# A change to a kernel

A Trainium2 kernel in raw Bass. Each change is traced through the code before it is run; then its result is given, and at the end why.

## The inputs

The reference program's inputs, by name, type and shape:

~~~text
x: float32 [12500, 256]
src: int32 [200000]
dst: int32 [200000]
L0_gnn_eps: float32 [1]
L0_gnn_W1: float32 [256, 512]
L0_gnn_b1: float32 [512]
L0_gnn_W2: float32 [512, 256]
L0_gnn_b2: float32 [256]
L0_gnn_gamma: float32 [256]
L0_gnn_beta: float32 [256]
L0_ffn_gate_w: float32 [256, 8]
L0_ffn_gate_b: float32 [8]
L0_ffn_w1: float32 [8, 256, 1024]
L0_ffn_b1: float32 [8, 1024]
L0_ffn_w2: float32 [8, 1024, 256]
L0_ffn_b2: float32 [8, 256]
~~~

## The kernel

This version passes the check below. Parts that the changes do not touch are left out, as marked.

~~~python
import itertools
import math
from contextlib import ExitStack
from dataclasses import dataclass
import numpy as np
import concourse.bass as bass
from concourse import mybir
ALU = mybir.AluOpType
ACT = mybir.ActivationFunctionType
AX = mybir.AxisListType
RMAX = bass.bass_isa.ReduceOp.max
F32 = mybir.dt.float32
F16 = mybir.dt.float16
I32 = mybir.dt.int32
P = 128
N = 12500
D = 256
NE = 200000
NX = 8
F = 1024
CAP = -(-5 * N // (4 * NX))
DK = D // P
H1 = 2 * D
H1C = H1 // P
FC = F // P
QT = 4
QN = QT * P
NQ = -(-N // QN)
# ... lines 29 to 33 left out
RG = 3
UNIT_TILES = ((24, 24, 24, 24, 16, 16, 16), (14, 14, 12, 12, 12), (12,) * 4, (10,) * 4, (11, 11, 10))
GROUPS = ((96, 4), (168, 2), (328, 1))
NU = len(UNIT_TILES)
# ... lines 38 to 56 left out
HI = 98
KEY = HI * TW
OH = KEY + P
CW = P + 8
XK = 4
SLOTS = QN * -(-CAP // QN)
SG = SLOTS // QN
ROW = D + 12
R5 = 5
X_SCALE, W_SCALE, MID_SCALE = 2.0 ** 10, 2.0 ** 8, 2.0 ** 4
# ... lines 67 to 70 left out
MIX = 4
PIECES = 2
# ... lines 73 to 82 left out
SPREAD = {n + 1: u for n, (u, i) in MIXED.items() if i == MIX - 1}
# ... lines 84 to 107 left out
def walk(engine, stages, count, ring):
    def step(s):
        for stage, lag in stages:
            if 0 <= s - lag < count:
                stage(s - lag, (s - lag) % ring, (s - lag) // ring)
    for s in range(ring):
        step(s)
    with engine.Fori(1, count // ring - 1) as it:
        for j in range(ring):
            for stage, lag in stages:
                stage(it * ring + j - lag, (j - lag) % ring, it if j >= lag else it - 1)
    for s in range(count - ring, count + max(lag for _, lag in stages)):
        step(s)
def wait_count(engine, sem, value, register, step=1):
    if isinstance(value, int):
        engine.wait_ge(sem, value)
    else:
        engine.wait_ge(sem, register)
        engine.reg_add(register, register, step)
def counter(engine, name, start):
    register = engine.alloc_register(name)
    engine.reg_mov(register, start)
    return register
def at(q, n=1):
    return bass.ds(q * n, n)
def kernel_program(nc, x, src, dst, src_tail, dst_tail, eps, W1, b1, W2, b2, gamma, beta, gate_w, gate_b,
                   w1, xb1, w2, xb2, out):
    table = nc.dram_tensor("table", (P, NB, 2 * D), F16, kind="Internal").ap()
    rows_of = nc.dram_tensor("rows_of", (P, EP), I32, kind="Internal").ap()
    targets = nc.dram_tensor("targets", (P, EP), I32, kind="Internal").ap()
    buf = nc.dram_tensor("slot_rows", (NX * SLOTS, ROW), F32, kind="Internal").ap()
    with ExitStack() as whole:
        def keep(name, shape, dt):
# ... lines 141 to 158 stand in the diff
                words, cols = halves.lend(I32, NG), halves.lend(I32, HG)
                plan = Plan(
                    cold=lend("cold", [P, NG * GT], F32), key=lend("key", [P, HT], F32), low=lend("low", [P, HT], F32),
                    words=words, cols=cols,
                    unit=lend("unit", [P, NU], I32), least=lend("least", [P, NG], F32),
                    above=lend("above", [P, NG], F32), below=lend("below", [P, NG], F32),
# ... lines 165 to 171 stand in the diff
                b2s = lend("b2s", [P, DK], F32)
                with ExitStack() as signals:
                    norm = stage_norm(nc, signals, x, src, dst, src_tail, dst_tail, eps, b1, b2, gamma, beta, table,
                                      rows_of, targets, ident, epsc, nodes, plan, halves, w1f, w2f, W1s, W2s, b1s, b2s,
# ... lines 176 to 186 stand in the diff
    node1: object
    ones: object
# ... lines 189 to 198 stand in the diff
        size = math.prod(shape) * (2 if dt == F16 else 4) // 4
        part = self.edge[:, self.taken:self.taken + size]
        self.taken += size
        assert self.taken <= 4 * DK * F
        names = "abcd"[:len(shape)]
        return part.bitcast(dt).rearrange(f"p ({' '.join(names)}) -> p {' '.join(names)}",
                                          **dict(zip(names, shape)))
# ... lines 206 to 236 left out
def flat32(tensor):
    return tensor[:, :, :].rearrange("p a b -> p (a b)")
def stage_norm(nc, signals, x, src, dst, src_tail, dst_tail, eps, b1, b2, gamma, beta, table, rows_of, targets,
               ident, epsc, nodes, plan, halves, w1f, w2f, W1s, W2s, b1s, b2s, gam, bet):
    with ExitStack() as ctx:
        def sb(name, shape, dt):
            return ctx.enter_context(nc.sbuf_tensor(name, shape, dt))
        def sem(name):
            return signals.enter_context(nc.semaphore(name))
        xin = flat32(plan.counts).bitcast(F32)[:, 0:R5 * QT * D].rearrange("p (r t d) -> p r t d", r=R5, t=QT)
# ... lines 247 to 250 left out
        st = halves.lend(F32, R5, QT, 6)
        mv = halves.lend(F32, R5, QT, 2)
        sd = halves.lend(F32, R5, QT)
# ... lines 254 to 280 left out
        s_x = [sem(f"n_x{j}") for j in range(R5)]
        s_tab = [sem(f"n_tab{j}") for j in range(R5)]
        s_pad, s_src, s_dst, s_w, s_eps = sem("n_pad"), sem("n_src"), sem("n_dst"), sem("n_w"), sem("n_eps_in")
        s_self, s_epsc, s_const, s_id = sem("n_self"), sem("n_epsc"), sem("n_const"), sem("n_id")
        s_stat, s_var, s_std, s_rst, s_xn = sem("n_stat"), sem("n_var"), sem("n_std"), sem("n_rst"), sem("n_xn")
        s_hi, s_lo = sem("n_hi"), sem("n_lo")
        s_ends, s_most, s_rng, s_rows, s_kept = sem("n_ends_s"), sem("n_most_s"), sem("n_rng"), sem("n_rows"), sem("n_kept")
# ... lines 288 to 290 left out
        def norm_sync(sp):
            def load(q, j, rnd):
                if not (isinstance(rnd, int) and rnd == 0):
                    sp.wait_ge(s_xn, q - R5 + 1)
                if isinstance(q, int) and q == NQ - 1:
                    sp.dma_start(xin[:, j, 0, :], x[q * QN:q * QN + P, :]).then_inc(s_x[j], 16)
                    sp.dma_start(xin[0:N - q * QN - P, j, 1, :], x[q * QN + P:N, :]).then_inc(s_x[j], 16)
                else:
                    sp.dma_start(xin[:, j, :, :],
                                 x[at(q, QN), :].rearrange("(t p) d -> p t d", p=P)).then_inc(s_x[j], 16)
            def store(q, j, rnd):
                sp.wait_ge(s_lo, q + 1)
                sp.dma_start(table[:, at(q, QT), :], pair[:, j, :, :]).then_inc(s_tab[j], 16)
# ... lines 304 to 376 left out
        def norm_vector(dve):
# ... lines 378 to 508 left out
            def columns():
# ... lines 510 to 524 left out
            walk(dve, [(stat, 0), (norm, 1), (low, 2), (ranges, 0)], NQ, R5)
            windows()
            words()
            columns()
            dve.wait_ge(s_rng, link[0])
# ... lines 530 to 536 stand in the diff
        def psum(name, shape, dt):
            return ctx.enter_context(nc.psum_tensor(name, shape, dt))
        def sem(name):
            return ctx.enter_context(nc.semaphore(name))
# ... lines 541 to 547 left out
        part = flat32(w1f).bitcast(F16)[:, 0:2 * XK * 2 * D].rearrange("p (r k d) -> p r k d", r=2, k=XK)
        tall = flat32(w2f).bitcast(F16)[:, 0:OR * OH].rearrange("p (r c) -> p r c", r=OR)
        ranges_of = flat32(w1f).bitcast(I32)[:, EP:EP + NP]
        counts = plan.counts
# ... lines 552 to 556 left out
        fixed = Fixed(zero[:, ends[0]:ends[1]], zero[:, ends[1]:ends[2]], zero[:, ends[2]:ends[3]].bitcast(F16),
# ... lines 558 to 571 left out
        s_w = sem("e_w")
# ... lines 573 to 576 left out
        s_hot, s_rel, s_sum, s_add, s_flush = sem("e_hot_s"), sem("e_rel_s"), sem("e_sum"), sem("e_add"), sem("e_flush")
# ... lines 578 to 582 left out
        s_part, s_used = [sem(f"e_part{h}") for h in range(2)], sem("e_used")
# ... lines 584 to 597 left out
        def tiles_at(n, r):
            tiles = TILES.get(n, ())
            parts = (0, 0, 1, 2) if n in SPREAD or n == 0 else (0, 1, 2, 3)
# ... lines 601 to 612 left out
        with nc.Block() as block:
            @block.sync
            def _(sp):
# ... lines 616 to 621 left out
                sp.wait_ge(norm.s_plan, 1)
                with sp.If(general_rounds(sp) > 0):
                    with sp.Fori(0, general_rounds(sp)) as g:
                        sp.wait_ge(s_pfree, g + 1)
                        sp.dma_start(some[:, 0, :], rows_of[:, at(g, PT)]).then_inc(s_pin, 16)
                        sp.dma_start(some[:, 1, :], targets[:, at(g, PT)]).then_inc(s_pin, 16)
                def clear(n):
                    sp.dma_start(buf[at(n, P * ZR), :].rearrange("(p r) d -> p (r d)", p=P), zero[:, :]).then_inc(s_zeroed, 16)
                def piece(number):
                    k, width = piece_columns(number)
                    sp.wait_ge(s_used, number + 1)
                    sp.dma_start(part[:, number % 2, 0:width, :], table[:, k:k + width, :]).then_inc(s_part[number % 2], 16)
                sp.wait_ge(s_zero, 1)
                for n in range(NIT):
# ... lines 636 to 639 left out
                        for r in range(RG):
                            sp.wait_ge(s_got[r], (n + 1) * (16 * GT))
                        indices(n + 2)
                    if n < ZEROS // 2:
# ... lines 644 to 649 stand in the diff
                pool.wait_ge(norm.s_kept, 32)
                nc.gpsimd.memset(zero[:, :], 0.0).then_inc(s_zero, 1)
                def gather(h, r):
                    for t in range(GT):
# ... lines 654 to 661 left out
                pool.wait_ge(norm.s_plan, 1)
                with pool.If(general_rounds(pool) > 0):
                    with pool.Fori(0, general_rounds(pool)):
                        pool.wait_ge(s_pin, pinned)
                        pool.reg_add(pinned, pinned, 32)
                        for t in range(PT):
                            pool.indirect_dma_start(
                                some_rows[:, t, :], None, table.rearrange("p h d -> (p h) d"),
                                bass.IndirectOffsetOnAxis(ap=some[:, 0, t:t + 1], axis=0)).then_inc(s_pgot, 16)
# ... lines 671 to 695 left out
                pool.wait_ge(s_blank, NU * COUNT_ZEROS)
                nc.gpsimd.memset(fixed.ones[:, :], 1.0).then_inc(s_ones, 1)
# ... lines 698 to 705 left out
            def _(pe):
                turn = counter(pe, "turn", 1)
                pe.sem_inc(s_pfree, 1)
                pe.wait_ge(s_init, 1)
                pe.wait_ge(norm.s_plan, 1)
                pe.wait_ge(norm.s_id, 2)
                with pe.If(general_rounds(pe) > 0):
                    with pe.Fori(0, general_rounds(pe)) as g:
                        first, end_ = block_range(pe, pe.value_load(ranges_of[0:1, at(g)], min_val=0, max_val=1 << 14))
                        pe.wait_ge(s_pgot, g * (16 * PT) + 16 * PT)
                        with pe.Fori(first, end_):
                            pe.wait_ge(s_phot, turn)
                            pe.wait_ge(s_padd, turn)
# ... lines 719 to 725 left out
                        pe.wait_ge(s_psum, pe.snap(pe.snap(turn) - 1))
# ... lines 727 to 883 left out
            def _(dve):
# ... lines 885 to 1000 left out
                def fold(u):
# ... lines 1002 to 1005 left out
                    nc.vector.tensor_tensor(wide, wide, counts[:, :, P:CW], ALU.add).then_inc(s_fold, 1)
                def spread(u, turns):
                    first = dve.snap(dve.value_load(plan.unit[0:1, u:u + 1], min_val=0, max_val=N) // P)
                    dve.wait_ge(s_used, (u + 1) * (MIX * RG * PIECES + 1) + 2)
                    dve.wait_ge(s_add, turns)
                    for half in range(2):
                        for b, mask in ((0, plan.upper), (1, plan.lower)):
                            row = blocks_of[:, block_no(dve.snap(first + b)), :].rearrange("p a d -> p (a d)")
# ... lines 1014 to 1017 left out
                def measure(q, width=QN):
                    dve.wait_ge(s_h2, ORDER.index(q) * DK + DK)
                    for c in range(DK):
                        nc.vector.bn_stats(stats[:, c, q * 6:q * 6 + 6], nodes[:, q, c * QN:c * QN + width])
                def rows(q, turns):
# ... lines 1023 to 1045 left out
                dve.wait_ge(s_sum, turn)
                dve.wait_ge(s_add, turn)
# ... lines 1048 to 1058 left out
class Route:
# ... lines 1060 to 1066 left out
    s_whi: object
    s_split: object
    s_tiles: object
def load_expert(sp, nc, w1, xb1, w2, w1f, w2f, b1f, e, signal):
    sp.dma_start(w1f[:, :, :], w1[at(e), :, :].rearrange("a (k p) f -> p (a k) f", p=P)).then_inc(signal, 16)
# ... lines 1072 to 1079 stand in the diff
        def psum(name, shape, dt):
            return ctx.enter_context(nc.psum_tensor(name, shape, dt))
        def sem(name):
            return signals.enter_context(nc.semaphore(name))
        rev, node1, ones, tri = fixed.rev, fixed.node1, fixed.ones, fixed.tri
        bnv = sb("r_bnv", [P, DK, 2], F32)
        bns = sb("r_bns", [P, DK], F32)
        bnr = sb("r_bnr", [P, DK], F32)
# ... lines 1088 to 1097 stand in the diff
        st = sb("r_st", [P, R5, QT, 6], F32)
        mv = sb("r_mv", [P, R5, QT, 2], F32)
        sd = sb("r_sd", [P, R5, QT], F32)
        lg = sb("r_lg", [P, QT, NX], F32)
        mx = sb("r_mx", [P, QT], F32)
        cand = sb("r_cand", [P, QT, NX], F32)
# ... lines 1104 to 1106 left out
        mine = sb("r_mine", [P, QT, NX], F32)
        pos = sb("r_pos", [P, QT], F32)
        slot = sb("r_slot", [P, QT], F32)
        over = sb("r_over", [P, QT], F32)
        slot2 = sb("r_slot2", [P, QT], F32)
# ... lines 1112 to 1126 stand in the diff
            sem("r_hbn_s"), sem("r_turn"), sem("r_x2_s"), sem("r_var"), sem("r_std"), sem("r_rstd"), sem("r_xn_s"),
            sem("r_back_s"), sem("r_xT_s"), sem("r_logit_s"))
# ... lines 1129 to 1162 stand in the diff
                pool.wait_ge(s_slot, q + 1)
# ... lines 1164 to 1178 stand in the diff
                        ins = nc.tensor.transpose(turned[:, t, k * P:(k + 1) * P],
                                                  hbn[:, k, t * P:(t + 1) * P], ident[:, :])
# ... lines 1181 to 1187 stand in the diff
                        ins = nc.tensor.transpose(back[:, k, t * P:(t + 1) * P],
                                                  xn[:, t, k * P:(k + 1) * P], ident[:, :])
# ... lines 1190 to 1197 stand in the diff
                                               start=(k == 0), stop=(k == DK - 1))
                ins.then_inc(s_logit, 1)
            def earlier(width, place, last):
                for t in range(QT):
                    ins = nc.tensor.matmul(count[:, 0:width, :], ones[:, :],
                                           seen[:, place, t, :].unsqueeze(1).broadcast_to((P, width, NX)),
                                           start=(last and t == 0), stop=(last and t == QT - 1))
# ... lines 1205 to 1211 stand in the diff
                for t in range(QT - 1):
                    ins = nc.tensor.matmul(count[:, t + 1:QT, :], ones[:, :],
                                           hot[:, t, :].unsqueeze(1).broadcast_to((P, QT - 1 - t, NX)),
# ... lines 1215 to 1221 stand in the diff
            act.wait_ge(s_bn, 1)
# ... lines 1223 to 1253 stand in the diff
        def route_vector(dve):
            for k in range(DK):
                ins = nc.vector.bn_aggr(bnv[:, k, :], stats[:, k, :])
            ins.then_inc(s_bn, 1)
            dve.wait_ge(s_bnsd, 1)
            nc.vector.reciprocal(bnr[:, :], bns[:, :]).then_inc(s_node, 1)
            dve.wait_ge(s_node, 1)
            nc.vector.tensor_tensor(scale[:, :], bnr[:, :], gam[:, :], ALU.mult).then_inc(s_node, 1)
            dve.wait_ge(s_node, 2)
            nc.vector.tensor_tensor(ms[:, :], bnv[:, :, 0], scale[:, :], ALU.mult).then_inc(s_node, 1)
            dve.wait_ge(s_node, 3)
            nc.vector.tensor_tensor(shift[:, :], bet[:, :], ms[:, :], ALU.subtract).then_inc(s_bn, 1)
            dve.wait_ge(s_gw, 32)
            dve.wait_ge(s_const, 1)
            nc.vector.tensor_scalar(pad[:, :], node1[:, :], float(N), SKIP, ALU.is_gt,
                                    ALU.mult).then_inc(s_offset, 1)
            dve.wait_ge(s_offset, 1)
# ... lines 1271 to 1305 stand in the diff
                else:
                    ins.then_inc(s_hotv, 1)
            def placed(q, k, ins=None):
                if ins is None:
                    dve.wait_ge(s_slotv, q * PLACE + k)
# ... lines 1311 to 1317 stand in the diff
                                                     gb[:, :].unsqueeze(1).broadcast_to((P, QT, NX)), ALU.add))
                if before:
                    dve.wait_ge(s_count, q)
                    dve.wait_ge(s_hot, q)
                    placed(p, 1, nc.vector.tensor_tensor(mine[:, :, :], count[:, :, :], hot[:, :, :], ALU.mult))
                picked(q, 1)
                picked(q, 2, nc.vector.tensor_reduce(mx[:, :], lg[:, :, :], AX.X, ALU.max))
                if before:
# ... lines 1326 to 1332 stand in the diff
                    placed(p, 3, nc.vector.scalar_tensor_tensor(out=slot[:, :], in0=best[:, :], scalar=-float(SLOTS),
# ... lines 1334 to 1340 stand in the diff
                    placed(p, 3)
                picked(q, 4)
                picked(q, 5, nc.vector.tensor_reduce(best[:, :], cand[:, :, :], AX.X, ALU.max))
                if before:
                    placed(p, 4)
                    placed(p, 5, nc.vector.tensor_tensor(slot2[:, :], slot[:, :], over[:, :], ALU.add))
                picked(q, 5)
                picked(q, 6, nc.vector.tensor_tensor(hot[:, :, :], rev[:, :].unsqueeze(1).broadcast_to((P, QT, NX)),
                                                     best[:, :].unsqueeze(2).broadcast_to((P, QT, NX)),
# ... lines 1350 to 1356 stand in the diff
                                        ALU.add).then_inc(s_hot, 1)
            def last_slots(p, i):
                dve.wait_ge(s_count, p + 1)
                dve.wait_ge(s_hot, p + 1)
# ... lines 1361 to 1363 left out
                placed(p, 2)
                placed(p, 3, nc.vector.scalar_tensor_tensor(out=slot[:, :], in0=best[:, :], scalar=-float(SLOTS),
                                                            in1=pos[:, :], op0=ALU.mult, op1=ALU.add))
                placed(p, 4, nc.vector.tensor_scalar(over[:, :], pos[:, :], float(CAP), SKIP, ALU.is_gt, ALU.mult))
# ... lines 1368 to 1376 stand in the diff
                                    ALU.add).then_inc(s_tiles, 1)
            dve.wait_ge(s_tiles, 1)
            nc.vector.tensor_scalar(tiles[:, 1, :], tiles[:, 0, :], 7, None, ALU.arith_shift_right).then_inc(s_tiles, 1)
            dve.wait_ge(s_tiles, 2)
            nc.vector.scalar_tensor_tensor(out=halves.words[:, :], in0=tiles[:, 1, 1:NX:2], scalar=32.0,
                                           in1=tiles[:, 1, 0:NX:2], op0=ALU.mult, op1=ALU.add).then_inc(s_tiles, 1)
            for j in range(R5):
                dve.wait_ge(s_scat[j], 16 * QT * (NQ // R5))
            dve.wait_ge(s_whi, 1)
            nc.vector.tensor_scalar(halves.b1[:, 0, :], b1f[:, :], MID_SCALE, None, ALU.mult)
            nc.vector.scalar_tensor_tensor(out=halves.w1l[:, 0, :, :], in0=w1f[:, :, :], scalar=W_SCALE,
                                           in1=halves.w1h[:, 0, :, :], op0=ALU.mult, op1=ALU.subtract)
            nc.vector.scalar_tensor_tensor(out=halves.w2l[:, 0, :, :], in0=w2f[:, :, :], scalar=W_SCALE,
# ... lines 1390 to 1396 stand in the diff
        def psum(name, shape, dt):
            return ctx.enter_context(nc.psum_tensor(name, shape, dt))
        def sem(name):
            return ctx.enter_context(nc.semaphore(name))
        NS = NX * SG
        R8 = 2 * SG
        RR = 4
        RW = R8
# ... lines 1405 to 1424 stand in the diff
        res = sb("x_res", [P, RR, QT, D], F32)
        nowhere = sb("x_nowhere", [16, 1], I32)
        s_still = sem("x_still_s")
        turned = psum("x_turned", [P, DK, QN], F32)
        up = psum("x_up", [P, MB, QN], F32)
        down = psum("x_down", [P, QT, D], F32)
        s_row = [sem(f"x_row{j}") for j in range(RW)]
        s_scat, s_landed = sem("x_scat"), sem("x_landed")
        s_w, s_whi, s_split, s_tiles = sem("x_w"), route.s_whi, route.s_split, route.s_tiles
# ... lines 1434 to 1438 left out
        def tile_counts(engine):
            word = engine.alloc_register("round_word")
            engine.wait_ge(s_tiles, 3)
# ... lines 1442 to 1459 left out
        with nc.Block() as block:
            @block.sync
            def _(sp):
                route.sync(sp)
                def weights(s, j, rnd):
# ... lines 1465 to 1467 left out
                    if isinstance(s, int) and e == 0:
                        sp.wait_ge(s_split, 1)
# ... lines 1470 to 1475 left out
                def bias(e, h):
                    sp.dma_start(b2s[:, h, :], xb2[at(e), :].broadcast_to((P, D))).then_inc(s_w, 16)
                def load(s, j, rnd):
                    if not (isinstance(s, int) and s < RW):
# ... lines 1480 to 1486 stand in the diff
                route.gpsimd(pool)
                ready = counter(pool, "x_ready", R8 + 1 - 3)
                take, branch = tile_counts(pool)
                lows = pool.alloc_register("lows_word")
                sent = pool.alloc_register("sent_word")
                bound = pool.to_reg(N - 1)
                def low_hidden(s, j, rnd):
                    def work():
                        if not (isinstance(s, int) and s < 2):
                            pool.wait_ge(s_down, s - 1)
                        for c in range(FC):
                            pool.wait_ge(s_mid, s * FC + c + 1)
                            nc.gpsimd.tensor_tensor(midl[:, j % 2, c, :], midf[:, c % MB, :], midh[:, j % 2, c, :],
                                                    ALU.subtract).then_inc(s_mlo, 1)
                    def skip():
                        if not (isinstance(s, int) and s == 0):
                            pool.wait_ge(s_mlo, s * FC)
                        pool.sem_inc(s_mlo, FC)
                    branch(lows, j, work, skip)
                def scatter(s, j, rnd):
                    def work():
                        for t in range(QT):
                            pool.indirect_dma_start(
                                out, bass.IndirectOffsetOnAxis(ap=nodei[:, j, t:t + 1], axis=0),
                                res[:, j % RR, t, :], None, bounds_check=bound, oob_is_err=False).then_inc(s_scat, 16)
                        pool.reg_add(sent_now, sent_now, 16 * QT)
                    wait_count(pool, s_res, s + 1, ready)
                    pool.wait_ge(s_scat, sent_now)
# ... lines 1515 to 1518 left out
                nc.gpsimd.memset(nowhere[:, :], N + 1).then_inc(s_still, 1)
                pool.wait_ge(s_still, 2)
                pool.indirect_dma_start(out, bass.IndirectOffsetOnAxis(ap=nowhere[:, :], axis=0), res[0:16, 0, 0, :], None,
                                        bounds_check=bound, oob_is_err=False).then_inc(s_scat, 16)
                pool.wait_ge(s_scat, 16)
# ... lines 1524 to 1526 left out
                pool.wait_ge(s_scat, sent_now)
                pool.sem_inc(s_landed, 1)
            @block.tensor
            def _(pe):
# ... lines 1531 to 1534 left out
                def turn(s, j, rnd):
# ... lines 1536 to 1543 left out
                def product_up(s, j, rnd):
                    h = j // SG
                    def work(tiles):
                        pe.wait_ge(s_split, expert(j, rnd) + 1)
                        pe.wait_ge(s_xlo, s + 1)
                        for c in range(FC):
                            cols = slice(c * P, (c + 1) * P)
                            if not (isinstance(s, int) and s == 0 and c < MB):
                                pe.wait_ge(s_mid, s * FC + c + 1 - MB)
# ... lines 1553 to 1558 left out
                    def skip():
                        if not (isinstance(s, int) and s == 0):
                            pe.wait_ge(s_up, s * FC)
                        pe.sem_inc(s_up, FC)
                    branch(ups, j, work, skip, narrow=True)
                def product_down(s, j, rnd):
                    h = j // SG
                    def work(tiles):
# ... lines 1567 to 1569 left out
                        for t in range(tiles):
                            rows = slice(t * P, (t + 1) * P)
# ... lines 1572 to 1584 left out
            def _(act):
# ... lines 1586 to 1588 left out
                def columns(s, j, rnd):
# ... lines 1590 to 1592 left out
                    nc.scalar.activation(xTh[:, j % 2, :, :], turned[:, :, :], ACT.Identity,
                                         scale=X_SCALE).then_inc(s_xT, 1)
# ... lines 1595 to 1599 left out
                def hidden(s, j, rnd):
                    h = j // SG
                    def work():
# ... lines 1603 to 1605 left out
                        for c in range(FC):
# ... lines 1607 to 1609 left out
                            for m in (midf[:, c % MB, :], midh[:, j % 2, c, :]):
                                ins = nc.scalar.activation(m, up[:, c % MB, :], ACT.Relu, bias=b1s[:, h, c:c + 1],
                                                           scale=MID_SCALE / (X_SCALE * W_SCALE))
# ... lines 1613 to 1725 left out
    ins, aps = {}, {}
# ... lines 1727 to 1733 left out
~~~

## The check

Each version is built for the chip and then run in the instruction-level simulator with its race detector on. The run must end, and the outputs must be finite and agree with the reference within bounds. A version can fail by a data race, a semaphore race, a deadlock, NaN or inf, wrong values, a read of memory that it has not written, or a refusal by the build. The simulator fills memory that was never written with NaN and refuses most reads of bytes that still belong to an earlier tile.

## Change 1, to the kernel above

~~~diff
--- before.py
+++ after.py
@@ -141,18 +141,21 @@
             return whole.enter_context(nc.sbuf_tensor(name, shape, dt))
         ident = keep("ident", [P, P], F32)
         epsc = keep("epsc", [P, 1], F32)
+        space = Space(keep("space", [P, HALVES + NQ * QT * D], F32))
         w1f = keep("w1f", [P, DK, F], F32)
         w2f = keep("w2f", [P, FC, D], F32)
         b1f = keep("b1f", [P, FC], F32)
-        halves = Halves(keep("halves", [P, 4, 2, DK * F], F16), keep("b1_two", [P, 2, FC], F32),
+        halves = Halves(space.halves, keep("b1_two", [P, 2, FC], F32),
                         keep("tile_words", [1, NX // 2], I32))
         with ExitStack() as gnn:
             def hold(name, shape, dt):
                 return gnn.enter_context(nc.sbuf_tensor(name, shape, dt))
-            nodes = hold("nodes", [P, NQ, QT * D], F32)
+            nodes = space.nodes
+            counts = hold("counts", [P, HI, CW], F16)
             stats = hold("stats", [P, DK, NQ * 6], F32)
             gam = hold("gam", [P, DK], F32)
             bet = hold("bet", [P, DK], F32)
+            ahead = Ahead(nc, whole, gnn, counts)
             with ExitStack() as edges:
                 def lend(name, shape, dt):
                     return edges.enter_context(nc.sbuf_tensor(name, shape, dt))
@@ -165,7 +168,7 @@
                     upper=lend("upper", [P, NU], F32), lower=lend("lower", [P, NU], F32),
                     general=lend("general", [P, 1], I32), base=lend("base", [P, NB], F32),
                     iota=lend("iota", [P, KEY], F16), ring=lend("ring", [P, 2 * P], F16),
-                    selfs=lend("selfs", [P, 1], F32), counts=lend("counts", [P, HI, CW], F16))
+                    selfs=lend("selfs", [P, 1], F32), counts=counts)
                 W1s = lend("W1s", [P, DK, H1], F32)
                 W2s = lend("W2s", [P, H1C, D], F32)
                 b1s = lend("b1s", [P, H1C], F32)
@@ -176,11 +179,34 @@
                                       gam, bet)
                     halves.taken = NG + HG
                     fixed = stage_edges(nc, norm, halves, table, rows_of, targets, buf, ident, nodes, plan, stats, w1f, w2f, W1, W2, W1s,
-                                W2s, b1s, b2s)
+                                W2s, b1s, b2s, x, gate_w, gate_b, w1, xb1, w2, b1f, ahead)
             signals = whole.enter_context(ExitStack())
-            route = stage_route(nc, signals, x, gate_w, gate_b, buf, out, ident, epsc, nodes, stats, gam, bet, w1, xb1, w2,
-                                w1f, w2f, b1f, halves, fixed)
-        stage_experts(nc, route, buf, w1, xb1, w2, xb2, out, ident, w1f, w2f, b1f, halves)
+            route = stage_route(nc, signals, x, buf, out, ident, epsc, nodes, space.rows, stats, gam, bet, w1f, w2f, b1f, halves,
+                                fixed, ahead)
+        stage_experts(nc, route, space, buf, w1, xb1, w2, xb2, out, ident, w1f, w2f, b1f, halves)
+HALVES = 4 * DK * F
+UNDER = NQ * QT * (ROW - D)
+class Space:
+    def __init__(self, memory):
+        self.memory, self.taken = memory, HALVES
+        self.halves = memory[:, 0:HALVES].bitcast(F16)
+        self.nodes = memory[:, HALVES:].rearrange("p (q n) -> p q n", q=NQ)
+        self.rows = memory[:, HALVES - UNDER:].rearrange("p (q t d) -> p q t d", q=NQ, t=QT)
+    def lend(self, dt, *shape):
+        size = math.prod(shape) * (2 if dt == F16 else 4) // 4
+        part = self.memory[:, self.taken:self.taken + size]
+        self.taken += size
+        assert self.taken <= HALVES + NQ * QT * D
+        names = "abcd"[:len(shape)]
+        return part.bitcast(dt).rearrange(f"p ({' '.join(names)}) -> p {' '.join(names)}",
+                                          **dict(zip(names, shape)))
+class Ahead:
+    def __init__(self, nc, signals, memory, counts):
+        self.xin = flat32(counts).bitcast(F32)[:, 0:R5 * QT * D].rearrange("p (r t d) -> p r t d", r=R5, t=QT)
+        self.gw = memory.enter_context(nc.sbuf_tensor("r_gw", [P, DK, NX], F32))
+        self.gb = memory.enter_context(nc.sbuf_tensor("r_gb", [P, NX], F32))
+        self.s_x = [signals.enter_context(nc.semaphore(f"r_x{j}")) for j in range(R5)]
+        self.s_gw, self.s_w = signals.enter_context(nc.semaphore("r_gw_s")), signals.enter_context(nc.semaphore("r_w"))
 @dataclass
 class Fixed:
     rev: object
@@ -189,10 +215,10 @@
     tri: object
 class Halves:
     def __init__(self, memory, b1, words):
-        flat = memory[:, :, :, :].rearrange("p w h n -> p (w h n)")
-        self.edge = flat.bitcast(F32)
-        self.w1h, self.w1l = (memory[:, i, :, :].rearrange("p h (k f) -> p h k f", k=DK) for i in range(2))
-        self.w2h, self.w2l = (memory[:, i, :, :].rearrange("p h (k d) -> p h k d", k=FC) for i in range(2, 4))
+        self.edge = memory.bitcast(F32)
+        parts = memory.rearrange("p (h w n) -> p h w n", h=2, w=4)
+        self.w1h, self.w1l = (parts[:, :, i, :].rearrange("p h (k f) -> p h k f", k=DK) for i in range(2))
+        self.w2h, self.w2l = (parts[:, :, i, :].rearrange("p h (k d) -> p h k d", k=FC) for i in range(2, 4))
         self.b1, self.words = b1, words
         self.taken = 0
     def lend(self, dt, *shape):
@@ -530,7 +556,7 @@
             dve.sem_inc(s_plan, 1)
         return Norm(norm_sync, norm_gpsimd, norm_scalar, norm_vector, s_tab, s_kept, s_lo, s_self, s_plan, s_id)
 def stage_edges(nc, norm, halves, table, rows_of, targets, buf, ident, nodes, plan, stats, w1f, w2f, W1, W2, W1s, W2s, b1s,
-                b2s):
+                b2s, x, gate_w, gate_b, w1, xb1, w2, b1f, ahead):
     with ExitStack() as ctx:
         def sb(name, shape, dt):
             return ctx.enter_context(nc.sbuf_tensor(name, shape, dt))
@@ -644,6 +670,13 @@
                         clear(n * 2)
                         clear(n * 2 + 1)
                 sp.wait_ge(s_zeroed, 16 * ZEROS)
+                sp.wait_ge(s_used, NU * (MIX * RG * PIECES + 1) + 2)
+                sp.dma_start(ahead.gw[:, :, :], gate_w.rearrange("(k p) e -> p k e", p=P)).then_inc(ahead.s_gw, 16)
+                sp.dma_start(ahead.gb[:, :], gate_b.unsqueeze(0).broadcast_to((P, NX))).then_inc(ahead.s_gw, 16)
+                for q in range(R5):
+                    sp.dma_start(ahead.xin[:, q, :, :],
+                                 x[q * QN:(q + 1) * QN, :].rearrange("(t p) d -> p t d", p=P)).then_inc(ahead.s_x[q], 16)
+                load_expert(sp, nc, w1, xb1, w2, w1f, w2f, b1f, 0, ahead.s_w)
             @block.gpsimd
             def _(pool):
                 norm.gpsimd(pool)
@@ -1072,8 +1105,8 @@
     sp.dma_start(w2f[:, :, :], w2[at(e), :, :].rearrange("a (k p) d -> p (a k) d", p=P)).then_inc(signal, 16)
     with nc.allow_non_contiguous_dma(reason="small vector"):
         sp.dma_start(b1f[:, :], xb1[at(e), :].rearrange("a (c p) -> p (a c)", p=P)).then_inc(signal, 16)
-def stage_route(nc, signals, x, gate_w, gate_b, buf, out, ident, epsc, nodes, stats, gam, bet, w1, xb1, w2, w1f, w2f,
-                b1f, halves, fixed):
+def stage_route(nc, signals, x, buf, out, ident, epsc, nodes, rows_of_quad, stats, gam, bet, w1f, w2f, b1f, halves, fixed,
+                ahead):
     with ExitStack() as ctx:
         def sb(name, shape, dt):
             return ctx.enter_context(nc.sbuf_tensor(name, shape, dt))
@@ -1088,10 +1121,7 @@
         scale = sb("r_scale", [P, DK], F32)
         ms = sb("r_ms", [P, DK], F32)
         shift = sb("r_shift", [P, DK], F32)
-        gw = sb("r_gw", [P, DK, NX], F32)
-        gb = sb("r_gb", [P, NX], F32)
-        xin = sb("r_xin", [P, R5, QT, D], F32)
-        row = sb("r_row", [P, R5, QT, ROW], F32)
+        gw, gb, xin, row = ahead.gw, ahead.gb, ahead.xin, rows_of_quad
         hbn = sb("r_hbn", [P, DK, QN], F32)
         xn = sb("r_xn", [P, QT, D], F32)
         xT = sb("r_xT", [P, DK, QN], F32)
@@ -1112,15 +1142,15 @@
         tiles = sb("r_tiles", [1, 2, NX], I32)
         pad = sb("r_pad", [P, NB], F32)
         offset = sb("r_offset", [P, NB], F32)
-        slots = sb("r_slots", [P, R5, QT], I32)
+        slots = sb("r_slots", [P, NQ, QT], I32)
         turned = psum("r_turned", [P, QT, D], F32)
         back = psum("r_back", [P, DK, QN], F32)
         logit = psum("r_logit", [P, QT, NX], F32)
         count = psum("r_count", [P, QT, NX], F32)
-        s_gw, s_const, s_rows, s_bn = sem("r_gw_s"), sem("r_const"), sem("r_rows"), sem("r_bn")
+        s_gw, s_const, s_bn = ahead.s_gw, sem("r_const"), sem("r_bn")
         s_bnsd, s_col, s_offset = sem("r_bnsd"), sem("r_col_s"), sem("r_offset_s")
-        s_w, s_whi, s_split, s_tiles = sem("r_w"), sem("x_whi"), sem("x_split"), sem("x_tiles_s")
-        s_x = [sem(f"r_x{j}") for j in range(R5)]
+        s_w, s_whi, s_split, s_tiles = ahead.s_w, sem("x_whi"), sem("x_split"), sem("x_tiles_s")
+        s_x = ahead.s_x
         s_out = [sem(f"r_out{j}") for j in range(R5)]
         s_scat = [sem(f"r_scat{j}") for j in range(R5)]
         s_hbn, s_turn, s_x2, s_var, s_std, s_rstd, s_xn, s_back, s_xT, s_logit = (
@@ -1129,34 +1159,38 @@
         s_stat, s_hotv, s_hot, s_count, s_slotv, s_slot, s_node = (
             sem("r_stat"), sem("r_hotv"), sem("r_hot_s"), sem("r_count_s"), sem("r_slotv"), sem("r_slot_s"),
             sem("r_node_s"))
+        PICK, PLACE = 6, 5
+        def in_turn(stages):
+            for s in range(NQ + max(lag for _, lag in stages)):
+                for stage, lag in stages:
+                    if 0 <= s - lag < NQ:
+                        stage(s - lag, (s - lag) % R5, (s - lag) // R5)
         def route_sync(sp):
-            sp.dma_start(gw[:, :, :], gate_w.rearrange("(k p) e -> p k e", p=P)).then_inc(s_gw, 16)
-            sp.dma_start(gb[:, :], gate_b.unsqueeze(0).broadcast_to((P, NX))).then_inc(s_gw, 16)
-            load_expert(sp, nc, w1, xb1, w2, w1f, w2f, b1f, 0, s_w)
             def load(q, j, rnd):
-                if not (isinstance(rnd, int) and rnd == 0):
-                    sp.wait_ge(s_x2, q - R5 + 1)
-                if isinstance(q, int) and q == NQ - 1:
+                sp.wait_ge(s_x2, q - R5 + 1)
+                if q == NQ - 1:
                     sp.dma_start(xin[:, j, 0, :], x[q * QN:q * QN + P, :]).then_inc(s_x[j], 16)
                     sp.dma_start(xin[0:N - q * QN - P, j, 1, :], x[q * QN + P:N, :]).then_inc(s_x[j], 16)
                 else:
                     sp.dma_start(xin[:, j, :, :],
-                                 x[at(q, QN), :].rearrange("(t p) d -> p t d", p=P)).then_inc(s_x[j], 16)
+                                 x[q * QN:(q + 1) * QN, :].rearrange("(t p) d -> p t d", p=P)).then_inc(s_x[j], 16)
             def store(q, j, rnd):
                 sp.wait_ge(s_x2, q + 1)
-                if isinstance(q, int) and q == NQ - 1:
-                    sp.dma_start(out[q * QN:q * QN + P, :], row[:, j, 0, 0:D]).then_inc(s_out[j], 16)
-                    sp.dma_start(out[q * QN + P:N, :], row[0:N - q * QN - P, j, 1, 0:D]).then_inc(s_out[j], 16)
+                if q == NQ - 1:
+                    sp.dma_start(out[q * QN:q * QN + P, :], row[:, q, 0, 0:D]).then_inc(s_out[j], 16)
+                    sp.dma_start(out[q * QN + P:N, :], row[0:N - q * QN - P, q, 1, 0:D]).then_inc(s_out[j], 16)
                 else:
-                    sp.dma_start(out[at(q, QN), :].rearrange("(t p) d -> p t d", p=P),
-                                 row[:, j, :, 0:D]).then_inc(s_out[j], 16)
-            walk(sp, [(load, 0), (store, 3)], NQ, R5)
+                    sp.dma_start(out[q * QN:(q + 1) * QN, :].rearrange("(t p) d -> p t d", p=P),
+                                 row[:, q, :, 0:D]).then_inc(s_out[j], 16)
+            for q in range(NQ):
+                store(q, q % R5, q // R5)
+                if q + R5 < NQ:
+                    load(q + R5, q % R5, q // R5 + 1)
             for j in range(R5):
                 sp.wait_ge(s_out[j], 16 * (NQ // R5) + (16 if j == (NQ - 1) % R5 else 0))
             for j in range(R5):
                 sp.wait_ge(s_scat[j], 16 * QT * (NQ // R5))
         def route_gpsimd(pool):
-            nc.gpsimd.memset(row[:, :, :, D + 3:D + 4], 0.0).then_inc(s_rows, 1)
             nc.gpsimd.memset(seen[:, :, :, :], 0.0).then_inc(s_const, 1)
             bound = pool.to_reg(NX * SLOTS - 1)
             def scatter(q, j):
@@ -1164,15 +1198,14 @@
                 pool.wait_ge(s_col, q + 1)
                 for t in range(QT):
                     pool.indirect_dma_start(
-                        buf, bass.IndirectOffsetOnAxis(ap=slots[:, j, t:t + 1], axis=0), row[:, j, t, :], None,
+                        buf, bass.IndirectOffsetOnAxis(ap=slots[:, q, t:t + 1], axis=0), row[:, q, t, :], None,
                         bounds_check=bound, oob_is_err=False).then_inc(s_scat[j], 16)
-            pool.wait_ge(s_rows, 1)
             for q in range(NQ):
                 scatter(q, q % R5)
         def route_tensor(pe):
             def turn(q, j, rnd):
                 pe.wait_ge(s_hbn, q + 1)
-                if not (isinstance(q, int) and q == 0):
+                if q > 0:
                     pe.wait_ge(s_x2, q)
                 for t in range(QT):
                     for k in range(DK):
@@ -1181,7 +1214,7 @@
                 ins.then_inc(s_turn, 1)
             def turn_back(q, j, rnd):
                 pe.wait_ge(s_xn, q + 1)
-                if not (isinstance(q, int) and q == 0):
+                if q > 0:
                     pe.wait_ge(s_xT, q)
                 for k in range(DK):
                     for t in range(QT):
@@ -1190,8 +1223,8 @@
                 ins.then_inc(s_back, 1)
             def gate(q, j, rnd):
                 pe.wait_ge(s_xT, q + 1)
-                if not (isinstance(q, int) and q == 0):
-                    pe.wait_ge(s_hot, q)
+                if q > 0:
+                    pe.wait_ge(s_hotv, (q - 1) * PICK + 1)
                 for t in range(QT):
                     for k in range(DK):
                         ins = nc.tensor.matmul(logit[:, t, :], xT[:, k, t * P:(t + 1) * P], gw[:, k, :],
@@ -1205,7 +1238,7 @@
                 return ins
             def counts(q, j, rnd):
                 pe.wait_ge(s_hot, q + 1)
-                if not (isinstance(q, int) and q == 0):
+                if q > 0:
                     pe.wait_ge(s_slot, q)
                 nc.tensor.matmul(count[:, :, :], tri[:, :], hot[:, :, :], start=True, stop=False)
                 earlier(QT, j, False)
@@ -1215,7 +1248,7 @@
                                            start=False, stop=(t == QT - 2))
                 ins.then_inc(s_count, 1)
             pe.wait_ge(s_gw, 32)
-            walk(pe, [(turn, 1), (counts, 4), (gate, 3), (turn_back, 2)], NQ, R5)
+            in_turn([(turn, 1), (gate, 3), (counts, 4), (turn_back, 2)])
             pe.wait_ge(s_slot, NQ)
             earlier(1, NQ % R5, True).then_inc(s_count, 1)
         def route_scalar(act):
@@ -1223,31 +1256,31 @@
             nc.scalar.activation(bns[:, :], bnv[:, :, 1], ACT.Sqrt, bias=epsc[:, 0:1]).then_inc(s_bnsd, 1)
             act.wait_ge(s_bn, 2)
             def norm(q, j, rnd):
-                if not (isinstance(q, int) and q == 0):
+                if q > 0:
                     act.wait_ge(s_turn, q)
                 for k in range(DK):
                     ins = nc.scalar.activation(
-                        hbn[:, k, :], nodes[:, at(q), k * QN:(k + 1) * QN].rearrange("p a b -> p (a b)"),
+                        hbn[:, k, :], nodes[:, q, k * QN:(k + 1) * QN],
                         ACT.Identity, bias=shift[:, k:k + 1], scale=scale[:, k:k + 1])
                 ins.then_inc(s_hbn, 1)
             def rows(q, j, rnd):
                 act.wait_ge(s_rstd, q * 2 + 2)
-                if not (isinstance(q, int) and q == 0):
+                if q > 0:
                     act.wait_ge(s_back, q)
                 for t in range(QT):
-                    ins = nc.scalar.activation(xn[:, t, :], row[:, j, t, 0:D], ACT.Identity,
-                                               bias=row[:, j, t, D + 1:D + 2], scale=row[:, j, t, D:D + 1])
+                    ins = nc.scalar.activation(xn[:, t, :], row[:, q, t, 0:D], ACT.Identity,
+                                               bias=row[:, q, t, D + 1:D + 2], scale=row[:, q, t, D:D + 1])
                 ins.then_inc(s_xn, 1)
             def std(q, j, rnd):
                 act.wait_ge(s_var, q + 1)
                 nc.scalar.activation(sd[:, j, :], mv[:, j, :, 1], ACT.Sqrt, bias=epsc[:, 0:1]).then_inc(s_std, 1)
             def columns(q, j, rnd):
                 act.wait_ge(s_back, q + 1)
-                if not (isinstance(q, int) and q == 0):
+                if q > 0:
                     act.wait_ge(s_logit, q)
                 nc.scalar.activation(xT[:, :, :], back[:, :, :], ACT.Identity).then_inc(s_xT, 1)
-                nc.scalar.activation(row[:, j, :, D + 2], node1[:, at(q, QT)], ACT.Identity).then_inc(s_col, 1)
-            walk(act, [(columns, 3), (rows, 2), (norm, 0), (std, 1)], NQ, R5)
+                nc.scalar.activation(row[:, q, :, D + 2], node1[:, q * QT:(q + 1) * QT], ACT.Identity).then_inc(s_col, 1)
+            in_turn([(columns, 3), (rows, 2), (norm, 0), (std, 1)])
             act.wait_ge(s_w, 48)
             nc.scalar.activation(halves.w1h[:, 0, :, :], w1f[:, :, :], ACT.Identity, scale=W_SCALE)
             nc.scalar.activation(halves.w2h[:, 0, :, :], w2f[:, :, :], ACT.Identity, scale=W_SCALE).then_inc(s_whi, 1)
@@ -1271,35 +1304,29 @@
             nc.vector.tensor_scalar(offset[:, :], pad[:, :], float(NX * SLOTS - 1), None,
                                     ALU.add).then_inc(s_offset, 1)
             dve.wait_ge(s_offset, 2)
-            dve.wait_ge(s_rows, 1)
-            stat_seen = counter(dve, "r_stat_seen", R5)
             def add(q, j, rnd):
                 dve.wait_ge(s_turn, q + 1)
-                if isinstance(q, int) and q == NQ - 1:
+                if q == NQ - 1:
                     dve.wait_ge(s_x[j], 16 * rnd + 32)
                 else:
                     dve.wait_ge(s_x[j], rnd * 16 + 16)
-                if not (isinstance(rnd, int) and rnd == 0):
-                    dve.wait_ge(s_out[j], rnd * 16)
-                    dve.wait_ge(s_scat[j], rnd * (16 * QT))
-                nc.vector.tensor_tensor(row[:, j, :, 0:D], turned[:, :, :], xin[:, j, :, :],
+                nc.vector.tensor_tensor(row[:, q, :, 0:D], turned[:, :, :], xin[:, j, :, :],
                                         ALU.add).then_inc(s_x2, 1)
                 dve.wait_ge(s_x2, q + 1)
                 for t in range(QT):
-                    ins = nc.vector.bn_stats(st[:, j, t, :], row[:, j, t, 0:D])
+                    ins = nc.vector.bn_stats(st[:, j, t, :], row[:, q, t, 0:D])
                 ins.then_inc(s_stat, 1)
-                wait_count(dve, s_stat, q + 1, stat_seen)
+                dve.wait_ge(s_stat, q + 1)
                 for t in range(QT):
                     ins = nc.vector.bn_aggr(mv[:, j, t, :], st[:, j, t, :])
                 ins.then_inc(s_var, 1)
             def norm(q, j, rnd):
                 dve.wait_ge(s_std, q + 1)
-                nc.vector.reciprocal(row[:, j, :, D], sd[:, j, :]).then_inc(s_rstd, 1)
+                nc.vector.reciprocal(row[:, q, :, D], sd[:, j, :]).then_inc(s_rstd, 1)
                 dve.wait_ge(s_rstd, q * 2 + 1)
-                nc.vector.scalar_tensor_tensor(out=row[:, j, :, D + 1], in0=mv[:, j, :, 0], scalar=-1.0,
-                                               in1=row[:, j, :, D], op0=ALU.mult, op1=ALU.mult
+                nc.vector.scalar_tensor_tensor(out=row[:, q, :, D + 1], in0=mv[:, j, :, 0], scalar=-1.0,
+                                               in1=row[:, q, :, D], op0=ALU.mult, op1=ALU.mult
                                                ).then_inc(s_rstd, 1)
-            PICK, PLACE = 6, 5
             def picked(q, k, ins=None):
                 if ins is None:
                     dve.wait_ge(s_hotv, q * PICK + k)
@@ -1311,7 +1338,7 @@
                 else:
                     ins.then_inc(s_slotv, 1)
             def route(q, j, rnd):
-                before = not (isinstance(q, int) and q == 0)
+                before = q > 0
                 p, i = q - 1, (j - 1) % R5
                 dve.wait_ge(s_logit, q + 1)
                 picked(q, 1, nc.vector.tensor_tensor(lg[:, :, :], logit[:, :, :],
@@ -1326,7 +1353,7 @@
                     placed(p, 1)
                     placed(p, 2, nc.vector.tensor_reduce(pos[:, :], mine[:, :, :], AX.X, ALU.add))
                 picked(q, 2)
-                picked(q, 3, nc.vector.tensor_tensor(row[:, j, :, D + 4:ROW], lg[:, :, :],
+                picked(q, 3, nc.vector.tensor_tensor(row[:, q, :, D + 4:ROW], lg[:, :, :],
                                                      mx[:, :].unsqueeze(2).broadcast_to((P, QT, NX)), ALU.subtract))
                 if before:
                     placed(p, 2)
@@ -1334,7 +1361,7 @@
                                                                 in1=pos[:, :], op0=ALU.mult, op1=ALU.add))
                 picked(q, 3)
                 picked(q, 4, nc.vector.scalar_tensor_tensor(
-                    out=cand[:, :, :], in0=row[:, j, :, D + 4:ROW], scalar=0.0,
+                    out=cand[:, :, :], in0=row[:, q, :, D + 4:ROW], scalar=0.0,
                     in1=rev[:, :].unsqueeze(1).broadcast_to((P, QT, NX)), op0=ALU.is_ge, op1=ALU.mult))
                 if before:
                     placed(p, 4, nc.vector.tensor_scalar(over[:, :], pos[:, :], float(CAP), SKIP, ALU.is_gt, ALU.mult))
@@ -1350,7 +1377,7 @@
                                                      ALU.is_equal))
                 if before:
                     placed(p, 5)
-                    nc.vector.tensor_tensor(slots[:, i, :], slot2[:, :], offset[:, at(p, QT)],
+                    nc.vector.tensor_tensor(slots[:, p, :], slot2[:, :], offset[:, p * QT:(p + 1) * QT],
                                             ALU.add).then_inc(s_slot, 1)
                 picked(q, 6)
                 nc.vector.tensor_tensor(seen[:, (j + 1) % R5, :, :], seen[:, j, :, :], hot[:, :, :],
@@ -1368,9 +1395,9 @@
                 placed(p, 4)
                 placed(p, 5, nc.vector.tensor_tensor(slot2[:, :], slot[:, :], over[:, :], ALU.add))
                 placed(p, 5)
-                nc.vector.tensor_tensor(slots[:, i, :], slot2[:, :], offset[:, at(p, QT)],
+                nc.vector.tensor_tensor(slots[:, p, :], slot2[:, :], offset[:, p * QT:(p + 1) * QT],
                                         ALU.add).then_inc(s_slot, 1)
-            walk(dve, [(add, 1), (route, 3), (norm, 1)], NQ, R5)
+            in_turn([(add, 1), (route, 3), (norm, 1)])
             last_slots(NQ - 1, (NQ - 1) % R5)
             dve.wait_ge(s_count, NQ + 1)
             nc.vector.tensor_scalar(tiles[:, 0, :], count[0:1, 0, :], float(CAP), float(P - 1), ALU.min,
@@ -1390,7 +1417,7 @@
                                            in1=halves.w2h[:, 0, :, :], op0=ALU.mult, op1=ALU.subtract).then_inc(s_split, 1)
         return Route(route_sync, route_gpsimd, route_tensor, route_scalar, route_vector, s_out, s_scat, s_whi, s_split,
                      s_tiles)
-def stage_experts(nc, route, buf, w1, xb1, w2, xb2, out, ident, w1f, w2f, b1f, halves):
+def stage_experts(nc, route, space, buf, w1, xb1, w2, xb2, out, ident, w1f, w2f, b1f, halves):
     with ExitStack() as ctx:
         def sb(name, shape, dt):
             return ctx.enter_context(nc.sbuf_tensor(name, shape, dt))
@@ -1405,20 +1432,20 @@
         MB = 4
         w1h, w1l, w2h, w2l, b1s, words = halves.w1h, halves.w1l, halves.w2h, halves.w2l, halves.b1, halves.words
         b2s = sb("x_b2s", [P, 2, D], F32)
-        row = sb("x_row", [P, RW, QT, ROW], F32)
-        xn = sb("x_xn", [P, QT, D], F32)
-        xTh = sb("x_xTh", [P, 2, DK, QN], F16)
-        xTl = sb("x_xTl", [P, 2, DK, QN], F16)
-        midf = sb("x_midf", [P, MB, QN], F32)
-        midh = sb("x_midh", [P, 2, FC, QN], F16)
-        midl = sb("x_midl", [P, 2, FC, QN], F16)
+        row = space.lend(F32, RW, QT, ROW)
+        xn = space.lend(F32, QT, D)
+        xTh = space.lend(F16, 2, DK, QN)
+        xTl = space.lend(F16, 2, DK, QN)
+        midf = space.lend(F32, MB, QN)
+        midh = space.lend(F16, 2, FC, QN)
+        midl = space.lend(F16, 2, FC, QN)
         ex = sb("x_ex", [P, QT, NX], F32)
         tot = sb("x_tot", [P, QT], F32)
         prob = sb("x_prob", [P, RW, QT], F32)
         gone = sb("x_gone", [P, QT], F32)
         nodei = sb("x_nodei", [P, RW, QT], I32)
-        yb = sb("x_yb", [P, QT, D], F32)
-        y = sb("x_y", [P, QT, D], F32)
+        yb = space.lend(F32, QT, D)
+        y = space.lend(F32, QT, D)
         up1 = sb("x_up1", [P, QT, D], F32)
         dn1 = sb("x_dn1", [P, QT, D], F32)
         fine = sb("x_fine", [P, QT, D], I32)
@@ -1480,7 +1507,8 @@
                         sp.wait_ge(s_res, s - RW + 1)
                     sp.dma_start(row[:, j, :, :],
                                  buf[at(s, QN), :].rearrange("(t p) d -> p t d", p=P)).then_inc(s_row[j], 16)
-                bias(0, 0)
+                    if isinstance(s, int) and s == 0:
+                        bias(0, 0)
                 walk(sp, [(load, 0), (weights, 3)], NS, R8)
             @block.gpsimd
             def _(pool):
~~~

### Trace

1. Hunks in order.
 - Top level: `space` holds halves and nodes in one tensor. `counts` and the `Ahead` tensors (gw, gb) move to `gnn`.
 - Classes: `Space` overlays `rows` on nodes and the top of halves. `Ahead` puts xin inside counts and owns s_x, s_gw, s_w.
 - `Halves`: layout changes from (w h n) to (h w n).
 - Edge sync: gate weights, five x quads and expert 0 are loaded early, behind `s_used`.
 - Route: row is indexed by q, slots become [P,NQ,QT], the D+3 memset and `s_rows` are removed, the ring waits on s_out and s_scat in `add` are removed, loops are unrolled, gate moves before counts with a wait on `s_hotv`.
 - Experts: eight buffers come from `space.lend`; `bias(0, 0)` follows the first load.

2. Sizes. NQ = 25, HALVES = 4*2*1024 = 8192 words, nodes 25*1024 = 25600 words. UNDER = 25*4*12 = 1200. Rows start at 6992 and need 25*1072 = 26800 words, ending at 33792 = 8192+25600, an exact fit. The old halves tensor held 4*2*2048 F16 = 8192 words, so the size is unchanged.

3. Does row q overwrite nodes still unread? Row q ends at 6992+(q+1)*1072; nodes q+1 start at 8192+(q+1)*1024. The first is not larger when 48(q+1) <= 1200, so q <= 24.
 - q=0: 8064 against 9216. q=12: 20928 against 21504. q=24: 33792, the end.
 - So row q touches only nodes up to q. ACT reads nodes q in `norm`, increments `s_hbn`; PE's turn waits q+1 and increments `s_turn`; DVE's `add` has `dve.wait_ge(s_turn, q + 1)` before it writes. ACT's D+2 write is behind `s_back` q+1, later still. Ordered.

4. Removed waits in `add`: `s_out[j]` and `s_scat[j]` protected a five-slot row ring. Each q now has its own row and slots, so no slot is rewritten during route. Final waits remain: s_out[4] gets four quads at 16 plus two DMAs, 96 = 16*5+16, and s_scat is 16*4*5 = 320 each.

5. Early x loads. Is xin (5120 words, 20480 bytes of counts' 98*136*2 = 26656) free? `sp.wait_ge(s_used, NU * (MIX * RG * PIECES + 1) + 2)` is 5*25+2 = 127. A piece takes XK = 4 of HI = 98 columns, so 25 pieces a unit, and `piece` waits number+1 with a start of 2; 127 is thus all 125 pieces consumed. `part` fills w1f (4096 F16 = 2048 words) and is free with the last piece. The matching last `spread(4)` waits on the same 127 and its printed lines read `blocks_of` and masks. The remaining uses of `tall` in w2f are left out.

6. x semaphore counts. The first five loads give 16 each. Route's `load` runs q = 5..24 and waits `s_x2` q-4, the add that freed the slot. For q=24, j=4, rnd=4: 64+32 = 96 matches `16 * rnd + 32`. For q=12, j=2, rnd=2: 48. The next load on a slot waits for an add that already waited on the previous load, so increments do not mix. Gate weights: 32 on s_gw; expert 0: 48 on s_w, as ACT waits.

7. New PE order: turn(s-1), gate(s-3), counts(s-4), turn_back(s-2). Is logit overwritten early? `picked(q, 1, ...)` copies logit to lg and increments s_hotv as the first of six; gate(q) waits (q-1)*6+1, for q=1 the value 1, for q=24 the value 139. Logit is free then. Cycle? gate(q) at step q+3 needs route(q-1)'s first operation, which needs gate(q-1) only. route(q-1) later needs counts(q-2), which PE runs at step q+2, needing hot of route(q-2) from DVE's step q+1. turn_back(q), columns(q) and rows(q) depend only on steps not later than their own. At the end counts(24) gets s_hot 25 after route(24), and last_slots follows. No cycle.

8. A new overlap: PE may write logit(q) while DVE reads count(q-2) in `mine`. The Trainium skill's PSUM page says a TensorE write and a VectorE read of one bank and quadrant collide. logit and count are distinct `psum_tensor` allocations of 128 bytes each. Whether they share a bank depends on allocator placement, which nothing printed settles; turned and back take two banks each, leaving room for separate ones.

9. Column D+3. Its memset is gone, and scatter still sends `row[:, q, t, :]` whole. Rows 1..24 place D+3 in node words (row 1, tile 0: 8323 >= 8192), which norm's full-width read needs written. Row 0's four land at 7251, 7519, 7787 and 8055, in halves. Their earlier writers are in left-out lends. Among the printed expert uses, none computes on D+3. Open, but without a shown failure.

10. `fixed` lies in `zero`, whose address is left out. Row 0 uses halves words 6992..8063, row 1 continues to 8191. ACT's late w1h and w2h for h=0 now take 0..1023 and 2048..3071, the DVE lows 1024..2047 and 3072..4095, below the rows. An overlap with `fixed` cannot be shown; the new layout visibly keeps the first half clear of rows.

11. Experts: lends total 8576+1024+1024+1024+2048+4096+4096+1024+1024 = 23936 <= 25600. The first load follows route_sync's s_out and s_scat waits, and pool's scatter waited s_slot and s_col, so all row readers are done. `bias(0, 0)` runs once at integer s = 0. Bitcasts and rearranges keep shapes; DVE, ACT and DMA operands stay in SBUF or legal PSUM.

12. Forecast: no certain fault. The riskiest new access is row q over nodes, closed by `dve.wait_ge(s_turn, q + 1)`. Residual doubt lies in the halves placement, `tall` and the logit/count banks. A pass is expected.

Verdict before the run: it passes the check (chance of passing: 66 in 100).

### Result

The version passed the check. It also gave the right result on a Trainium2 chip.

## Why change 1 passed

A near version failed with a data race:

~~~text
RaceCondition: Single-core race (core 0)
WRITE(r_slots) without proper synchronization with prior op READ(r_slots) that updates r_scat0 to 16, but this WRITE only waited on r_scat0 >= 0.
Prior Instruction I-29233 :  PL DMACopy wait:S[r_col_s]>=1 out=[dt.float32@slot_rows_set:[[268, 16384], [1, 268]]] in=[dt.float32@space_set+6992:[[33792, 128], [1, 268]], dt.int32@r_slots_set:[[20, 128], [1, 1]], R[Pool_val_16383_29229]] queue=qPoolDynamic mode=Copy oob_is_err=False cce_op=AluOpType.bypass single_packet=False ant_dge_precooked=False  update:S[r_scat0]+=16
[cut]
~~~

From that version to this one:

~~~diff
--- before.py
+++ after.py
@@ -1143,5 +1143,5 @@
         pad = sb("r_pad", [P, NB], F32)
         offset = sb("r_offset", [P, NB], F32)
-        slots = sb("r_slots", [P, R5, QT], I32)
+        slots = sb("r_slots", [P, NQ, QT], I32)
         turned = psum("r_turned", [P, QT, D], F32)
         back = psum("r_back", [P, DK, QN], F32)
@@ -1199,5 +1199,5 @@
                 for t in range(QT):
                     pool.indirect_dma_start(
-                        buf, bass.IndirectOffsetOnAxis(ap=slots[:, j, t:t + 1], axis=0), row[:, q, t, :], None,
+                        buf, bass.IndirectOffsetOnAxis(ap=slots[:, q, t:t + 1], axis=0), row[:, q, t, :], None,
                         bounds_check=bound, oob_is_err=False).then_inc(s_scat[j], 16)
             for q in range(NQ):
@@ -1378,5 +1378,5 @@
                 if before:
                     placed(p, 5)
-                    nc.vector.tensor_tensor(slots[:, i, :], slot2[:, :], offset[:, p * QT:(p + 1) * QT],
+                    nc.vector.tensor_tensor(slots[:, p, :], slot2[:, :], offset[:, p * QT:(p + 1) * QT],
                                             ALU.add).then_inc(s_slot, 1)
                 picked(q, 6)
@@ -1396,5 +1396,5 @@
                 placed(p, 5, nc.vector.tensor_tensor(slot2[:, :], slot[:, :], over[:, :], ALU.add))
                 placed(p, 5)
-                nc.vector.tensor_tensor(slots[:, i, :], slot2[:, :], offset[:, p * QT:(p + 1) * QT],
+                nc.vector.tensor_tensor(slots[:, p, :], slot2[:, :], offset[:, p * QT:(p + 1) * QT],
                                         ALU.add).then_inc(s_slot, 1)
             in_turn([(add, 1), (route, 3), (norm, 1)])
~~~

Removing `dve.wait_ge(s_out[j], rnd * 16)` and `dve.wait_ge(s_scat[j], rnd * (16 * QT))` from `add` leaves DVE with no wait for the scatters while route still produces. That is sound only if nothing a scatter reads is rewritten. A scatter reads two things: the row and its offsets. Rows became `row[:, q, t, :]`, one per quad, and the offsets became `slots = sb("r_slots", [P, NQ, QT], I32)`, written at `slots[:, p, :]` and read at `slots[:, q, t:t + 1]`, each once.

The near version kept `[P, R5, QT]`, `slots[:, i, :]` and `slots[:, j, t:t + 1]`. Quad 5 then writes the offsets of quad 0. The message names that pair: a write of r_slots against the read by a Pool indirect DMA that raises r_scat0 to 16, the first scatter on that semaphore, with a step of 20 words a partition (5 × 4) and the write waiting only for r_scat0 >= 0. In the kernel before the change the same ring was protected by the `s_scat[j]` wait in `add`. The rule, from the message: a rewrite must be ordered after the DMA's read is complete, for example by a wait for the DMA's own semaphore.

The other tight place is rows over nodes: row q ends no later than node q+1 begins, and `dve.wait_ge(s_turn, q + 1)` orders the write after the reads of nodes q.

The trace in hindsight. Step 4 decided it: the removed waits guarded a ring, and rows and slots now have one place per quad. Step 3's arithmetic holds: 48(q+1) <= 1200 up to q = 24. The sums recount: UNDER 1200, lends 23936, waits 127, 96 and 320.

Step 1 miscounts: nine buffers, not eight, come from `space.lend`, as the nine terms in step 11 show. Step 10's placement of the split parts holds: the rows start at 6992 and the split parts use words 0 to 4095, which agrees with the code.

Step 9 says row 0's four D+3 words lie in halves at 7251, 7519, 7787 and 8055; that is right, and their earlier writers are not printed. Steps 5, 8 and 10 also rested on left-out lines or placement. The pass shows that the checker found no fault in `tall`, `fixed`, the logit and count banks, or these words on this run.

To carry over. When a change drops the waits that guarded a ring, check that every operand of the asynchronous reader, an indirect DMA's offsets as well as its data, has left the ring.
